# A change to a kernel

A Trainium2 kernel in raw Bass. Each change is traced through the code before it is run; then its result is given, and at the end why.

## The inputs

From the reference program:

~~~python
kernel_name = 'mk_hybrid_d2_jaxref_r8_3f3c28'
~~~

The reference program's inputs, by name, type and shape:

~~~text
L0_attn_a_x: float32 [4, 1024, 128]
L0_attn_a_W_in: float32 [128, 128]
L0_attn_a_b_in: float32 [128]
L0_attn_a_log_A: float32 [16, 8]
L0_attn_a_B_p: float32 [16, 8]
L0_attn_a_C_p: float32 [16, 8]
L0_attn_a_W_out: float32 [128, 128]
L0_attn_a_b_out: float32 [128]
L0_attn_a_gamma: float32 [128]
L0_attn_a_beta: float32 [128]
L0_attn_b_Wq: float32 [128, 128]
L0_attn_b_bq: float32 [128]
L0_attn_b_Wk: float32 [128, 128]
L0_attn_b_bk: float32 [128]
L0_attn_b_Wv: float32 [128, 128]
L0_attn_b_bv: float32 [128]
L0_ffn_gate: float32 [128, 8]
L0_ffn_experts_w1: float32 [8, 128, 512]
L0_ffn_experts_w2: float32 [8, 512, 128]
L0_ffn_experts_w3: float32 [8, 128, 512]
L1_attn_a_Wq: float32 [128, 128]
L1_attn_a_bq: float32 [128]
L1_attn_a_Wk: float32 [128, 128]
L1_attn_a_bk: float32 [128]
L1_attn_a_Wv: float32 [128, 128]
L1_attn_a_bv: float32 [128]
L1_attn_a_Wp: float32 [128, 128]
L1_attn_a_bp: float32 [128]
L1_attn_a_rel_bias_table: float32 [32, 16]
L1_attn_b_w_qkv: float32 [128, 3072]
L1_attn_b_w_out: float32 [1024, 128]
L1_attn_b_ln_g: float32 [128]
L1_attn_b_ln_b: float32 [128]
L1_attn_b_mem_beta: float32 [1, 16, 1, 1]
L1_ffn_w_router: float32 [128, 4]
L1_ffn_w_v: float32 [4, 128, 1024]
L1_ffn_w_proj: float32 [4, 512, 128]
~~~

## The kernel

This version passes the check below. Parts that the changes do not touch are left out, as marked.

~~~python
from contextlib import ExitStack
import concourse.bass as bass
from concourse import mybir
F32 = mybir.dt.float32
U32 = mybir.dt.uint32
I32 = mybir.dt.int32
ALU = mybir.AluOpType
ACT = mybir.ActivationFunctionType
AX_X = mybir.AxisListType.X
P = 128
BATCH, SEQ = 4, 1024
NT = BATCH * SEQ // P
CT = 4
CHUNK = CT * P
# ... lines 15 to 19 left out
    def sb(self, name, shape, dt=F32):
        return self.ctx.enter_context(self.nc.sbuf_tensor(f"{self.prefix}_{name}", shape, dt))
    def ps(self, name, shape, dt=F32):
# ... lines 23 to 45 left out
def bl(ap, n):
    return ap.unsqueeze(2).to_broadcast([ap.shape[0], ap.shape[1], n])
# ... lines 48 to 73 left out
        last = nc.vector.bn_stats(raw[:, k, :], tile_of(g.X, c * CT + k))
    ch.link(last)
    for k in range(CT):
        last = nc.vector.bn_aggr(g.mv4[:, k, :], raw[:, k, :])
    ch.link(last)
    return nc.vector.tensor_copy(g.MV[:, bass.ds(c * CT, CT), :], g.mv4[:])
def ssm_layer(nc, g, x, w_in_t, b_in, log_a, b_p, c_p, w_out_t, b_out, gamma, beta):
    with ExitStack() as ctx:
# ... lines 82 to 101 left out
        made, params_turned, params_ready, e_ready, setup = (s.sem(n) for n in ("made", "params_turned", "params_ready", "e_ready", "setup"))
# ... lines 103 to 110 left out
        with nc.Block() as block:
# ... lines 112 to 123 left out
            def _(pool):
                nc.gpsimd.memset(g.ident[:], 0.0).then_inc(made, 1)
# ... lines 126 to 142 left out
            def _(act):
# ... lines 144 to 163 left out
                def copy_turned(c):
# ... lines 165 to 167 left out
                    nc.scalar.activation(xt[:, c % 2, :], ps_t[c % 2][:], ACT.Copy).then_inc(xt_ready, 1)
# ... lines 169 to 211 left out
            def _(pe):
# ... lines 213 to 229 left out
                def output(c):
                    pe.wait_ge(y_ready, c + 1)
                    for k in range(CT):
                        last = nc.tensor.matmul(ps_o[c % 2][:, k, :], y[:, c % 2, k * P:k * P + P], woc[:], start=False, stop=True,
                                                skip_group_check=True)
# ... lines 235 to 237 left out
                nc.tensor.transpose(ps_o[1][:, 0, 0:4], params[:], g.ident[0:4, 0:4]).then_inc(params_turned, 1)
# ... lines 239 to 256 left out
            def _(dve):
# ... lines 258 to 272 left out
                def constants():
# ... lines 274 to 281 left out
                    nc.vector.tensor_copy(decay[:], cols[:, 4:5].to_broadcast([P, CHUNK])).then_inc(setup, 1)
                    dve.wait_ge(setup, 5)
                def scan(c):
# ... lines 285 to 289 left out
                    first = 0.0 if c % 2 == 0 else y[:, 0, CHUNK - 1:CHUNK]
                    nc.vector.tensor_tensor_scan(y[:, c % 2, :], decay[:], bh[:, c % 2, :], first, ALU.mult, ALU.add).then_inc(y_ready, 1)
# ... lines 292 to 351 left out
def expert_layer(nc, g, name, experts, top, weights, gate_w, up_of, down, result=None):
# ... lines 353 to 356 left out
    SLOTS = K + E - 1
# ... lines 358 to 362 left out
    with ExitStack() as ctx:
# ... lines 364 to 371 left out
        first = s.sb("first", [P, NT])
# ... lines 373 to 379 left out
        tiles, done, start = s.sb("tiles", [P, E]), s.sb("done", [P, E]), s.sb("start", [P, E])
# ... lines 381 to 388 left out
        sums, codes = s.sb("sums", [P, top, SLOTS]), s.sb("codes", [P, top, SLOTS])
        held, past_mid, tok, second, spare = (s.sb(n, [P, SLOTS]) for n in ("held", "past_mid", "tok", "second", "spare"))
# ... lines 391 to 401 left out
        ps = s.ps("ps", [P, 8, 512])
# ... lines 403 to 409 left out
        S = {n: s.sem(n) for n in names}
# ... lines 411 to 422 left out
        with nc.Block() as block:
            @block.sync
            def _(sp):
# ... lines 426 to 435 left out
                if result is not None:
                    for c in range(NC_):
                        if pool_adds(c):
                            sp.wait_ge(S["x_ready"], c + 1 if top == 2 else c // 2 + 1)
# ... lines 440 to 444 left out
            def _(pool):
# ... lines 446 to 469 left out
                pool.sem_inc(S["made"], 1)
# ... lines 471 to 488 left out
                for c in range(NC_):
                    if pool_adds(c):
# ... lines 491 to 500 left out
                        nc.gpsimd.tensor_tensor(xc, xc, got[:, top - 1, c * CT:c * CT + CT, :], ALU.add).then_inc(S["x_ready"], 1)
            @block.scalar
            def _(act):
# ... lines 504 to 506 left out
                nc.scalar.activation(gate_wide[:, 0:E], gate_w[:], ACT.Copy).then_inc(S["gate_ready"], 1)
                def logits_copied(b):
                    act.wait_ge(S["lg_ready"], 4 * b + 4)
                    nc.scalar.activation(turned_lg[:, b, :], ps[:, 4 + b, :], ACT.Copy).then_inc(S["lg_copied"], 1)
                for c in range(NC_):
# ... lines 512 to 514 left out
                    nc.scalar.activation(xt[:, c % 4, :], ps[:, c % 4, :], ACT.Copy).then_inc(S["xt_ready"], 1)
# ... lines 516 to 519 left out
                nc.scalar.activation(later_bf[:], later[:], ACT.Copy).then_inc(S["later_ready"], 1)
# ... lines 521 to 528 left out
                def turned_rows(n):
                    act.wait_ge(S["x_turned"], n + 1)
                    nc.scalar.activation(xst[:, n % 2, :], ps[:, 4, 0:P], ACT.Copy).then_inc(S["xst_ready"], 1)
# ... lines 532 to 536 left out
                def up_weights(n):
                    e = nc.values_load(table_e[0:1, n:n + 1], engines=(mybir.EngineType.Activation,), min_val=0, max_val=E - 1,
                                       skip_runtime_bounds_check_because="table_e counts the experts that end before a slot and is cut at E - 1 by VectorE")
                    if n >= WS:
                        act.wait_ge(S["u_ready"], n - WS + 1)
                    nc.scalar.activation(up_w[:, n % WS, :], up_of(e), ACT.Copy).then_inc(S["up_copied"], 1)
# ... lines 543 to 560 left out
            def _(pe):
# ... lines 562 to 604 left out
                def turn_rows(n):
# ... lines 606 to 608 left out
                    nc.tensor.transpose(ps[:, 4, 0:P], xs[:, n % XS, :], g.ident[:]).then_inc(S["x_turned"], 1)
# ... lines 610 to 627 left out
                for n in range(SLOTS):
# ... lines 629 to 635 left out
                    up(n, CHUNK, 2 + n % 2).then_inc(S["u_ready"], 1)
# ... lines 637 to 644 left out
            def _(dve):
# ... lines 646 to 712 left out
                nc.vector.tensor_copy(token_at[:], tok[:]).then_inc(S["table_ready"], 1)
# ... lines 714 to 717 left out
                nc.vector.tensor_tensor(result_at[:], tok[:], spare[:], ALU.add).then_inc(S["place_ready"], 1)
# ... lines 719 to 723 left out
                def hidden(n):
                    dve.wait_ge(S["silu_ready"], n + 1)
                    dve.wait_ge(S["u_ready"], n + 1)
# ... lines 727 to 750 left out
                def measure(c):
                    if pool_adds(c):
                        dve.wait_ge(S["x_ready"], c + 1 if top == 2 else c // 2 + 1)
# ... lines 754 to 768 left out
def landmark_layer(nc, g, wq, bq, wk, bk, wv, bv):
# ... lines 770 to 775 left out
    with ExitStack() as ctx:
# ... lines 777 to 783 left out
        nmx, sums, rs = s.sb("nmx", [P, NT, 2]), s.sb("sums", [P, NT, 2]), s.sb("rs", [P, NT, 2])
# ... lines 785 to 792 left out
        loaded, made, spread = (s.sem(n) for n in ("loaded", "made", "spread"))
# ... lines 794 to 802 left out
        with nc.Block() as block:
# ... lines 804 to 834 left out
            def _(act):
                nc.scalar.activation(std[:], g.MV[:, :, 1], ACT.Sqrt, bias=g.eps[:, 0:1]).then_inc(std_ready, 1)
                def copy_xt(c):
                    act.wait_ge(turned, c + 1)
                    nc.scalar.activation(xt[:, c // 2 % 2, c % 2, :], ps_o[:].rearrange("p a b -> p (a b)"), ACT.Copy).then_inc(xt_ready, 1)
# ... lines 840 to 846 left out
                def copy_eqt(k):
# ... lines 848 to 851 left out
                    nc.scalar.activation(eqt[:, b % 2, h * CT:h * CT + CT, :], ps_t[:], ACT.Copy).then_inc(eqt_ready, 1)
# ... lines 853 to 864 left out
            def _(pe):
# ... lines 866 to 879 left out
                def sum_tile(n):
# ... lines 881 to 892 left out
                    nc.tensor.transpose(ps_t[:, n % CT, :], eq[:, n % 4, :], g.ident[:]).then_inc(summed, 1)
# ... lines 894 to 915 left out
                nc.tensor.matmul(ps_sum[:, 1, 0:3 * P], g.ones[0:1, :], brow[:].rearrange("p a b -> p (a b)"), start=True, stop=True).then_inc(spread, 1)
# ... lines 917 to 943 left out
            def _(dve):
# ... lines 945 to 947 left out
                for c in range(AHEAD):
# ... lines 949 to 952 left out
                    if c == 0:
                        dve.wait_ge(spread, 1)
                        nc.vector.tensor_copy(bias[:], ps_sum[:, 1, 0:3 * P]).then_inc(spread, 1)
                dve.wait_ge(spread, 2)
# ... lines 957 to 1017 left out
def causal_layer(nc, g, wq, bq, wk, bk, wv, bv, wp, bp, table, wq_sw, bq_sw, wk_sw, bk_sw, rope, onehot):
    H, D = 16, 8
# ... lines 1020 to 1135 left out
    with ExitStack() as ctx:
# ... lines 1137 to 1157 left out
        pt = s.sb("pt", [P, 8, CHUNK])
        ysb, yrs = s.sb("ysb", [P, 2, CHUNK]), s.sb("yrs", [P, TB, G4])
        yy = s.sb("yy", [P, TB, P])
        oT = s.sb("oT", [P, SEQ])[:]
# ... lines 1162 to 1167 left out
        ps = s.ps("ps", [P, 8, 512])
# ... lines 1169 to 1187 left out
        st_ready, bias_added, p_ready, pv_done = (s.sem(n) for n in ("st_ready", "bias_added", "p_ready", "pv_done"))
# ... lines 1189 to 1200 left out
        with nc.Block() as block:
            @block.sync
            def _(sp):
# ... lines 1204 to 1223 left out
                def stack(u):
# ... lines 1225 to 1229 left out
                    heads = slice(gr * G4, gr * G4 + G4)
                    q_rows = dram_pieces[0][b % 2].rearrange("a d h t -> (a d) h t")[:, heads]
                    k_rows = dram_pieces[1][b % 2].rearrange("d c h t -> (d c) h t")[:, heads]
                    sp.dma_start(stacks[0:KD, u % 3, 0], q_rows.unsqueeze(1).to_broadcast([NP * D, NP, G4, SEQ])).then_inc(stacks_loaded[u % 3], 16)
                    for a in range(NP):
                        sp.dma_start(stacks[a * NP * D:(a + 1) * NP * D, u % 3, 1], k_rows).then_inc(stacks_loaded[u % 3], 16)
# ... lines 1236 to 1244 left out
                sp.dma_start(dram_toeplitz, bass.AP(dram_bias.tensor, P - 1, [[384, H], [-1, P], [1, W2]])).then_inc(toeplitz_stored, 16)
# ... lines 1246 to 1248 left out
            def _(pool):
# ... lines 1250 to 1257 left out
                nc.gpsimd.memset(vp[:, :, :, :, D:D + 1], 1.0).then_inc(filled, 1)
# ... lines 1259 to 1292 left out
            def _(act):
                nc.scalar.activation(norm_std[:], g.MV[:, :, 1], ACT.Sqrt, bias=g.eps[:, 0:1]).then_inc(std_ready, 1)
                def turn_bias(gr, n):
                    heads = slice(gr * G4 // 2, gr * G4 // 2 + G4 // 2)
                    turned = slot_row(n).rearrange("p (h r w) -> p r h w", r=2, w=W2)
                    act.wait_ge(slot_filled, n + 1)
                    nc.scalar.activation(bias_kp[:, 0, heads], turned[:, 0], ACT.Copy).then_inc(bias_copied, 1)
                    nc.scalar.activation(bias_kd[:, heads], turned[:, 1], ACT.Copy).then_inc(bias_copied, 1)
                    act.wait_ge(bias_rest1, gr + 1)
                    nc.scalar.activation(bias_kp[:, 1, heads], bias_rest[:, gr], ACT.Copy).then_inc(bias2, 1)
                def turn_x(b, n):
                    act.wait_ge(slot_filled, n + 1)
                    nc.scalar.activation(xt[:], slot_row(n), ACT.Copy).then_inc(xt_ready, 1)
                    act.wait_ge(xt_ready, b + 1)
                    act.sem_inc(slot_free[n % 2], 1)
                def split(b, side, part):
# ... lines 1309 to 1312 left out
                    for h, cols in enumerate(halves_of(b)):
                        if part == 0:
                            act.wait_ge(full_ready, projected(b, side, (h + 1) * len(parts_of(b)) // len(halves_of(b)) - 1))
                            nc.scalar.activation(piece[:, 0, cols], full[:, cols], ACT.Copy).then_inc(piece1, 1)
                        if part == 2:
                            act.wait_ge(rest1, pieces_made(b, side, h))
                            nc.scalar.activation(piece[:, 1, cols], full[:, cols], ACT.Copy).then_inc(piece2, 1)
                def values(b, n):
                    act.wait_ge(slot_filled, n + 1)
                    nc.scalar.activation(vp[:, b % 2, :, :, 0:D], slot(n).rearrange("p a (t h d) -> p (a t) h d", t=CT, d=D), ACT.Copy).then_inc(vp_ready, 1)
                    act.wait_ge(vp_ready, b + 1)
                    act.sem_inc(slot_free[n % 2], 1)
                def scores(u, bi, j0):
                    lo, mid, hi = span(*blocks[bi])
                    c0 = blocks[bi][0] * CHUNK
                    for j in range(j0, j0 + 2):
# ... lines 1329 to 1337 left out
                        nc.scalar.activation(pt[:, i % 8, lo - c0:hi - c0], ps[:, tile_bank(i), lo - c0:hi - c0], ACT.Exp, scale=SCALE).then_inc(p_ready, 1)
                def copy_y(u, bi):
# ... lines 1340 to 1343 left out
                    nc.scalar.activation(ysb[:, k % 2, :], ps[:, 7, :], ACT.Copy).then_inc(y_copied, 1)
                def turn_y(b, n):
                    act.wait_ge(slot_filled, n + 1)
                    nc.scalar.activation(oT, slot_row(n), ACT.Copy).then_inc(oT_ready, 1)
# ... lines 1348 to 1351 left out
            def _(pe):
# ... lines 1353 to 1356 left out
                nc.tensor.transpose(ps[:, S0, 0:5], brows[:], g.ident[0:5, 0:5]).then_inc(brows_turned, 1)
                pe.wait_ge(table_loaded, 16 * 2)
                pe.wait_ge(filled, 2)
                nc.tensor.matmul(ps[0:H, 0, 0:384], table_sb[:, :], pick_sb, start=True, stop=True).then_inc(slot_filled, 1)
# ... lines 1361 to 1405 left out
                def lower(u, n):
                    pe.wait_ge(m_ready, u + 1)
                    claim(n)
                    nc.tensor.transpose(slot_row(n)[0:ROWS, 0:P], m_all[:], g.ident[:]).then_inc(slot_filled, 1)
                def scores(u, bi, j0):
# ... lines 1411 to 1419 left out
                    for j in range(j0, j0 + 2):
                        i = u * NS + bi * G4 + j
                        if i >= NSB:
                            pe.wait_ge(p_ready, i - NSB + 1)
# ... lines 1424 to 1430 left out
                def products(u, bi):
# ... lines 1432 to 1440 left out
                    for j in range(G4):
                        i = u * NS + bi * G4 + j
                        pe.wait_ge(p_ready, i + 1)
                        nc.tensor.matmul(ps[32 * j:32 * j + D + 1, 7, lo - c0:hi - c0], vp[:, b % 2, kt, gr * G4 + j, :], pt[:, i % 8, lo - c0:hi - c0],
                                         start=(kt == 0), stop=(kt == 4 * q4 + 3), skip_group_check=True).then_inc(pv_done, 1)
# ... lines 1446 to 1457 left out
                def out(b, n):
                    pe.wait_ge(oT_ready, b + 1)
                    claim(n)
                    for h in range(2):
                        for k in range(CT):
                            last = nc.tensor.matmul(slot(n)[:, h, k * P:k * P + P], oT[:, h * CHUNK + k * P:h * CHUNK + k * P + P], w[:, 5, :],
# ... lines 1464 to 1468 left out
            def _(dve):
                ch = Chain(dve, chain)
                nc.vector.tensor_copy(ident_bf[:], g.ident[:]).then_inc(ident_ready, 1)
# ... lines 1472 to 1474 left out
                def turn_x(b, n):
                    if b == 0:
# ... lines 1477 to 1480 left out
                        nc.vector.tensor_copy(bias_rows, ps[0:H, 0, 0:384]).then_inc(bias_made, 1)
# ... lines 1482 to 1486 left out
                        nc.vector.tensor_copy(bv_wide[:], bv_col.to_broadcast([P, P])).then_inc(bv_spread, 1)
# ... lines 1488 to 1521 left out
                def turn_bias(gr, n):
                    heads = slice(gr * G4 // 2, gr * G4 // 2 + G4 // 2)
                    turned = slot_row(n).rearrange("p (h r w) -> p r h w", r=2, w=W2)
                    dve.wait_ge(bias_copied, 2 * gr + 2)
                    nc.vector.tensor_tensor(bias_rest[:, gr], turned[:, 0], bias_kp[:, 0, heads], ALU.subtract).then_inc(bias_rest1, 1)
# ... lines 1527 to 1529 left out
                    nc.vector.tensor_tensor(bias_kp[:, 2, heads], bias_rest[:, gr], bias_kp[:, 1, heads], ALU.subtract).then_inc(bias_split, 1)
# ... lines 1531 to 1571 left out
                def gather_y(u, n):
# ... lines 1573 to 1577 left out
                    ch.link(nc.vector.reciprocal(yrs[:], turned[:, :, :, D]))
                    nc.vector.tensor_tensor(yy[:, :, gr * G4 * D:gr * G4 * D + G4 * D].rearrange("p t (j d) -> p t j d", d=D),
                                            turned[:, :, :, 0:D], yrs[:].unsqueeze(3).to_broadcast([P, TB, G4, D]), ALU.mult).then_inc(yy_ready, 1)
                    dve.wait_ge(yy_ready, u + 1)
                    dve.sem_inc(slot_free[n % 2], 1)
                def out(b, n):
# ... lines 1584 to 1589 left out
                    if b == BATCH - 1:
# ... lines 1591 to 1600 left out
def memory_layer(nc, g, wq, wk, wv, w_out, ln_g, ln_b, mem_beta, rope):
    H, D, SEG = 16, 64, 32
    W = SEQ // SEG
    QH = 4
    NQ = H // QH
    PB = QH // 2
    SCALE = D ** -0.5
    E1 = D + 1
    PR, NU, SC = 0, PB * E1, 2 * PB * E1
    UP, OT = 4, 192
    N = W * NQ
    LEARNED = N - NQ
    GROUP = 4 * NQ
    with ExitStack() as ctx:
        s = Scope(nc, ctx, "im")
        norm = Norm(nc, g, s)
        w2 = s.sb("w2", [P, 2, H // 2, P])
        wv_s = s.sb("wv", [P, H * D])
        wo = s.sb("wo", [P, H // 2, P])
        lncol = s.sb("lncol", [P, 2])
        cs = s.sb("cs", [P, 2, SEG])
        mask = s.sb("mask", [P, PB, SEG])
        gate = s.sb("gate", [P, 3, H])
        xn = s.sb("xn2", [P, 2, CT, P])
        XT = s.sb("xt_all", [P, W, BATCH * SEG])
        ee, rr, below = s.sb("ee", [P, 4 * P]), s.sb("rr", [P, 4 * P]), s.sb("below", [P, 4 * P])
        t1, t2, mates = s.sb("t1", [P, 4 * P]), s.sb("t2", [P, 2, 4 * P]), s.sb("mates", [P, 2, 4 * P])
        rope_qk = s.sb("rope_qk", [P, 2, 2 * PB, P])
        el = s.sb("el", [P, 3, 2 * PB, P])
        mem = s.sb("mem", [P, NQ, BATCH, PB, E1])
        lift = s.sb("lift", [P, NQ, 2, QH * D])
        uu = s.sb("uu", [P, 2, QH, E1])
# ... lines 1633 to 1640 stand in the diff
        raw = s.sb("raw", [P, BATCH, 6])
        ps = s.ps("ps", [P, 8, 512])
        b_qk, b_lift = ps[:, 2, :], ps[:, 3, :]
        b_up = ps[:, UP:UP + BATCH, 0:PB * E1]
        b_ot = ps[:, UP:UP + PB, OT:OT + P]
# ... lines 1646 to 1652 stand in the diff
        def both_banks(first, width):
            return ps[:, 0:2, first:first + width]
        def pairs(ap):
            return ap.rearrange("p (e k) d -> p e k d", e=2)
        def over(ap, n):
            return ap.rearrange("p (e k) -> p e k", e=2).unsqueeze(3).to_broadcast([P, 2, PB, n])
        def sorted_heads(ap):
            return ap.rearrange("p (k e) d -> p e k d", e=2)
        prev_view, num_view = (both_banks(c, PB * E1).rearrange("p e (k d) -> p e k d", k=PB) for c in (PR, NU))
        score_view = both_banks(SC, PB * SEG)
        def values_of(j):
            return lift[:, j % NQ, 0].rearrange("p (h d) -> p h d", h=QH)
        parts = [(i, PB * q) for i in range(W // 4) for q in range(NQ)]
        products, added_in, stats_in = {}, {}, {}
        for p, (i, first) in enumerate(parts):
            for b in range(BATCH):
                slot = GROUP * (i + 1) + 4 + (2 * first + b) // (1 if i < W // 4 - 2 else 2)
                if i == W // 4 - 1:
                    slot = N + 1 + first // PB
                products.setdefault(slot, []).append((p, b))
            added_in[slot + 1] = p
            if p % NQ == NQ - 1 and i < W // 4 - 1:
                for b in range(BATCH):
                    stats_in[slot + 2 + b] = (i, b)
        adds_by = [sum(at <= k for at in added_in) for k in range(N + 7)]
        def idle(*_):
            pass
        with nc.Block() as block:
            @block.sync
            def _(sp):
# ... lines 1683 to 1690 left out
                for k in range(N):
# ... lines 1692 to 1697 left out
            def _(pool):
                nc.gpsimd.memset(mask[:], 0.0).then_inc(S["made"], 1)
                for b in range(BATCH):
                    pool.wait_ge(S["made"], b + 1)
                    nc.gpsimd.affine_select(out=mask[32 * b:32 * b + 32], in_=mask[32 * b:32 * b + 32], compare_op=ALU.is_ge, fill=-1.0e30,
                                            base=0, pattern=[[0, PB], [-1, SEG]], channel_multiplier=1).then_inc(S["made"], 1)
                pool.wait_ge(S["made"], 5)
                nc.gpsimd.memset(mem[:], 0.0).then_inc(S["made"], 1)
                pool.wait_ge(S["made"], 6)
                nc.gpsimd.memset(mem[:, :, :, :, D:E1], -1.0e-6).then_inc(S["made"], 1)
# ... lines 1708 to 1732 stand in the diff
                    pool.wait_ge(S["ab_used"], k + 1)
                    pool.wait_ge(mates_ready[k % 2], 32 * (k // 2 + 1))
                    nc.gpsimd.tensor_tensor(rope_qk[:, k % 2].rearrange("p a b -> p (a b)"), t1[:], mates[:, k % 2, :], ALU.subtract).then_inc(S["rope_ready"], 1)
                def features(k):
                    pool.wait_ge(S["below_exp"], k + 1)
                    if k >= 3:
                        pool.wait_ge(S["recalled"], k - 2)
                    nc.gpsimd.tensor_tensor(el[:, k % 3].rearrange("p a b -> p (a b)"), ee[:], rr[:], ALU.add).then_inc(S["el_ready"], 1)
                for k in range(N + 3):
# ... lines 1742 to 1748 stand in the diff
            def _(act):
                norm.act_std(act)
                act.wait_ge(S["rows_loaded"], 32)
                for c in range(2 * BATCH):
                    b, h = c // 2, c % 2
                    act.wait_ge(S["turned"], c + 1)
                    nc.scalar.activation(XT[:, h * 16:h * 16 + 16, b * SEG:b * SEG + SEG], ps[:, 2 + c % 2, :].rearrange("p (w t) -> p w t", t=SEG), ACT.Identity,
                                         scale=lncol[:, 0:1], bias=lncol[:, 1:2]).then_inc(S["xt_ready"], 1)
                act.wait_ge(S["gate_loaded"], 16)
                nc.scalar.activation(gate[:, 1, :], gate[:, 0, :], ACT.Exp, scale=-1.0)
                nc.scalar.activation(gate[:, 2, :], gate[:, 0, :], ACT.Exp).then_inc(S["g_ready"], 1)
                def copy_out(j):
                    act.wait_ge(S["weighed"], j + 1)
                    w, q = j // NQ, j % NQ
                    if j >= 2 * GROUP and j % GROUP == 0:
                        act.wait_ge(S["out_ready"], 4 * NQ * (j // GROUP - 1))
                    nc.scalar.activation(oT[:, w // 4 % 2, q * PB:q * PB + PB, :, w % 4, :], b_ot.rearrange("p n (b t) -> p n b t", t=SEG), ACT.Copy).then_inc(S["ot_copied"], 1)
                def features(k):
                    act.wait_ge(S["proj_ready"], k + 1)
                    if k:
                        act.wait_ge(S["el_ready"], k)
                    nc.scalar.activation(below[:], b_qk, ACT.Relu, scale=-1.0).then_inc(S["below_ready"], 1)
                    nc.scalar.activation(rr[:], b_qk, ACT.Relu).then_inc(S["er_ready"], 1)
                    act.wait_ge(S["below_ready"], k + 1)
                    nc.scalar.activation(ee[:], below[:], ACT.Exp, scale=-1.0).then_inc(S["below_exp"], 1)
                def recall(j):
                    act.wait_ge(S["nm_ready"], j + 1)
                    if j:
                        act.wait_ge(S["pn_ready"], j)
                    for h in range(QH):
                        last = nc.scalar.activation(pe_[:, h, :], s1[:, h, :], ACT.Exp, bias=nm[:, h:h + 1], accum_out=sm[:, j % 2, h:h + 1])
                    last.then_inc(S["p_ready"], 1)
                def lift_out(k):
                    act.wait_ge(S["lift_ready"], k + 1)
                    if k >= NQ:
                        act.wait_ge(S["weighed"], k - NQ + 1)
                    nc.scalar.activation(lift[:, k % NQ].rearrange("p a b -> p (a b)"), b_lift, ACT.Copy).then_inc(S["lifted"], 1)
                for k in range(-1, N + 5):
                    if 0 <= k - 4 < N:
                        copy_out(k - 4)
                    if 0 <= k < N:
                        lift_out(k)
                    if k + 1 < N:
                        features(k + 1)
                    if 0 <= k - 2 < N:
                        recall(k - 2)
            @block.tensor
            def _(pe):
                def for_heads(fn):
                    for blk in range(PB):
                        for b in range(BATCH):
                            for parity in range(2):
                                last = fn(slice(D * parity, D * parity + D), parity, blk, b, slice(SEG * b, SEG * b + SEG))
                    return last
                def score(j):
                    r = j % 2
                    pe.wait_ge(S["rope_ready"], j + 1)
                    if j:
                        pe.wait_ge(S["m1_ready"], j)
                    for_heads(lambda half, bank, blk, b, tok: nc.tensor.matmul(ps[tok, bank, SC + blk * SEG:SC + blk * SEG + SEG], rope_qk[half, r, blk, tok], rope_qk[half, r, PB + blk, tok],
                                                                               start=True, stop=True, skip_group_check=True)).then_inc(S["scored"], 1)
                def weigh(j):
                    pe.wait_ge(S["m1_ready"], j + 1)
                    if LEARNED:
# ... lines 1813 to 1825 stand in the diff
                    if j >= NQ:
                        pe.wait_ge(S["mem_ready"], j - NQ + 1)
                    for_heads(lambda half, bank, blk, b, tok: nc.tensor.matmul(ps[tok, bank, PR + blk * E1:PR + blk * E1 + E1], el[half, r, PB + blk, tok], mem[half, q, b, blk, :],
                                                                               start=True, stop=True, skip_group_check=True))
                def num(j):
                    q, r = j % NQ, j % 3
                    for_heads(lambda half, bank, blk, b, tok: nc.tensor.matmul(ps[tok, bank, NU + blk * E1:NU + blk * E1 + E1], el[half, r, blk, tok], mem[half, q, b, blk, :],
                                                                               start=True, stop=True, skip_group_check=True)).then_inc(S["recalled"], 1)
                def lift_values(k):
                    q = k % NQ
                    if k:
                        pe.wait_ge(S["lifted"], k)
                    nc.tensor.matmul(b_lift[:, 0:QH * D], XT[:, k // NQ, :], wv_s[:, q * QH * D:(q + 1) * QH * D], start=True, stop=True)
                def project(k):
                    q = k % NQ
# ... lines 1841 to 1843 left out
                    x = XT[:, k // NQ, :]
                    for i in range(2):
                        for n in range(PB):
                            c = (i * PB + n) * P
                            last = nc.tensor.matmul(b_qk[:, c:c + P], w2[:, i, q * PB + n, :], x, start=True, stop=True)
                    last.then_inc(S["proj_ready"], 1)
                def product(k, p, b):
                    i, first = parts[p]
                    pe.wait_ge(S["ot_copied"], GROUP * i + 3 * NQ + first // PB + 1)
                    pe.wait_ge(S["mem_ready"], min(k - 3, LEARNED))
                    if p:
                        pe.wait_ge(S["x_ready"], p)
                    for f in range(first, first + PB):
                        last = nc.tensor.matmul(b_out[:, b // 2, b % 2, :], oT[:, i % 2, f, b].rearrange("p s t -> p (s t)"), wo[:, f, :], start=(f == first), stop=(f == first + PB - 1))
                    last.then_inc(S["out_ready"], 1)
                def learn(j):
                    r = j % 2
                    pe.wait_ge(S["u_ready"], j + 1)
                    pe.wait_ge(S["lifted"], j + 1)
                    if j:
                        pe.wait_ge(S["mem_ready"], j)
                        pe.wait_ge(S["ot_copied"], j)
                    if adds_by[j + 3]:
                        pe.wait_ge(S["x_ready"], adds_by[j + 3])
                    keys = lift[:, j % NQ, 1].rearrange("p (n f) -> p n f", f=P)
                    for blk in range(PB):
                        for parity in range(2):
                            half = slice(D * parity, D * parity + D)
                            for b in range(BATCH):
                                tok = slice(SEG * b, SEG * b + SEG)
                                nc.tensor.matmul(b_up[half, b, blk * E1:blk * E1 + E1], keys[tok, blk, half], uu[tok, r, PB * parity + blk, :],
                                                 start=True, stop=False, skip_group_check=True)
                            for b in range(BATCH):
                                tok = slice(SEG * b, SEG * b + SEG)
                                last = nc.tensor.matmul(b_up[half, b, blk * E1:blk * E1 + D], keys[tok, blk, half], values_of(j)[tok, 2 * blk + parity, :],
                                                        start=False, stop=True, skip_group_check=True)
                    last.then_inc(S["upd_ready"], 1)
                def lift_keys(k):
                    pe.wait_ge(S["el_ready"], k + 1)
# ... lines 1883 to 1889 stand in the diff
                        pe.wait_ge(S["xt_ready"], c - 1)
                    for n in range(CT):
                        last = nc.tensor.transpose(ps[:, 2 + c % 2, n * P:n * P + P], xn[:, c % 2, n, :], g.ident[:])
                    last.then_inc(S["turned"], 1)
                pe.wait_ge(S["xt_ready"], 2 * BATCH)
                pe.wait_ge(S["loaded"], 80)
                for k in range(-1, N + 5):
                    if 0 <= k - 2 < N:
                        score(k - 2)
                        prev(k - 2)
                    if 0 <= k < N:
                        lift_values(k)
                    if 0 <= k - 4 < N:
                        weigh(k - 4)
                    if 0 <= k - 2 < N:
                        num(k - 2)
                    if 0 <= k < N:
                        lift_keys(k)
                    if k + 1 < N:
# ... lines 1909 to 1914 left out
            def _(dve):
                norm.dve_rstd(dve)
                for c in range(2 * BATCH):
                    if c >= 2:
                        dve.wait_ge(S["turned"], c - 1)
                    for n in range(CT):
                        t = c * CT + n
# ... lines 1922 to 1928 stand in the diff
                nc.vector.reciprocal(share[:], gate[:, 2, :]).then_inc(S["share_ready"], 1)
                dve.wait_ge(S["loaded"], 80)
                seg = lambda ap: ap.rearrange("p (n t) -> p n t", t=SEG)
                tab = lambda i: bc(cs[:, i, :], 4 * P // SEG)
                def remember(j):
                    dve.wait_ge(S["upd_ready"], j + 1)
                    m = mem[:, j % NQ].rearrange("p b k e -> p b (k e)")
# ... lines 1936 to 1945 left out
                def shares(j):
                    dve.wait_ge(S["p_ready"], j + 1)
                    nc.vector.reciprocal(rs[:], sm[:, j % 2]).then_inc(S["rsum_ready"], 1)
                def scale_p(j):
                    dve.wait_ge(S["rsum_ready"], j + 1)
                    nc.vector.tensor_tensor(pn[:], pe_[:], bl(rs[:], SEG), ALU.mult).then_inc(S["pn_ready"], 1)
# ... lines 1952 to 1958 stand in the diff
                    dve.wait_ge(S["recalled"], j + 1)
                    nc.vector.scalar_tensor_tensor(s1[:].rearrange("p (e k) t -> p e (k t)", e=2), score_view, SCALE, bc(mask[:].rearrange("p k t -> p (k t)"), 2),
                                                   ALU.mult, ALU.add).then_inc(S["s1_ready"], 1)
                    nc.vector.reciprocal(rd[:].rearrange("p (e k) -> p e k", e=2), prev_view[:, :, :, D]).then_inc(S["rd_ready"], 1)
                    dve.wait_ge(S["s1_ready"], j + 1)
                    nc.vector.tensor_reduce(nm[:], s1[:], AX_X, ALU.max, negate=True).then_inc(S["nm_ready"], 1)
                    dve.wait_ge(S["rd_ready"], j + 1)
                    nc.vector.scalar_tensor_tensor(dn[:].rearrange("p (e k) -> p e k", e=2), num_view[:, :, :, D], -1.0e-6,
                                                   gate[:, 1, q * QH:q * QH + QH].rearrange("p (k e) -> p e k", e=2), ALU.add, ALU.mult).then_inc(S["den_ready"], 1)
                    if 2 <= j < LEARNED:
                        dve.wait_ge(S["upd_ready"], j - 1)
                    nc.vector.tensor_tensor(pairs(uu[:, r, :, 0:D]), prev_view[:, :, :, 0:D], over(rd[:], D), ALU.mult).then_inc(S["u_ready"], 1)
                    dve.wait_ge(S["den_ready"], j + 1)
                    nc.vector.reciprocal(dn[:], dn[:]).then_inc(S["dn_ready"], 1)
                    dve.wait_ge(S["dn_ready"], j + 1)
                    if j >= 2:
                        dve.wait_ge(S["weighed"], j - 1)
                    nc.vector.tensor_tensor(sorted_heads(m1[:, r]), num_view[:, :, :, 0:D], over(dn[:], D), ALU.mult).then_inc(S["m1_ready"], 1)
                def add(p):
                    tile = parts[p][0]
                    dve.wait_ge(S["out_ready"], BATCH * (p + 1))
                    if p:
                        dve.wait_ge(S["x_ready"], p)
                    rows = g.X[:, tile:NT:SEQ // P, :].rearrange("p (c d) f -> p c d f", c=2)
                    nc.vector.tensor_tensor(rows, rows, b_out, ALU.add).then_inc(S["x_ready"], 1)
                def row_stats(i, b):
                    dve.wait_ge(S["x_ready"], NQ * (i + 1))
                    nc.vector.bn_stats(raw[:, b, :], g.X[:, i + b * (SEQ // P), :]).then_inc(S["stats"], 1)
                def row_sums(i, b):
                    dve.wait_ge(S["stats"], BATCH * i + b + 1)
                    nc.vector.bn_aggr(g.MV[:, i + b * (SEQ // P), :], raw[:, b, :])
                for k in range(N + 6):
                    if 0 <= k - 4 < LEARNED:
                        remember(k - 4)
                    if k < N:
                        sines(k)
                    if k < N:
                        cosines(k)
                    if 0 <= k - 3 < N:
                        shares(k - 3)
                    if 0 <= k - 3 < N:
                        scale_p(k - 3)
                        turn_p(k - 3)
                    if k in added_in:
                        add(added_in[k])
                    if k - 1 in stats_in:
                        row_sums(*stats_in[k - 1])
                    if k in stats_in:
                        row_stats(*stats_in[k])
                    if 0 <= k - 2 < N:
                        recall(k - 2)
                for b in range(BATCH):
                    row_stats(W // 4 - 1, b)
                for b in range(BATCH):
# ... lines 2013 to 2016 left out
def build(nc, a, out):
    with ExitStack() as ctx:
# ... lines 2019 to 2022 left out
        g.ident, g.ones = s.sb("ident", [P, P]), s.sb("ones", [P, P])
        g.eps, g.iota8 = s.sb("eps", [P, 1]), s.sb("iota8", [P, 8])
        g.stored = s.sem("stored")
        E0, E1 = a["L0_ffn_gate"].shape[1], a["L1_ffn_w_router"].shape[1]
# ... lines 2027 to 2053 left out
        layers = [
            lambda: ssm_layer(nc, g, *(a["L0_attn_a_" + n] for n in ("x", "W_in", "b_in", "log_A", "B_p", "C_p", "W_out", "b_out", "gamma", "beta"))),
# ... lines 2056 to 2069 left out
def shape_constants():
    import math
    import numpy as np
    T, D = 1024, 8
    inv = (1.0 / 10000.0 ** (np.arange(0, D, 2, dtype=np.float32) / D)).astype(np.float32)
# ... lines 2075 to 2096 left out
def kernel(**inputs):
# ... lines 2098 to 2104 left out
    for name in ("Wq", "bq", "Wk", "bk"):
        m = _np.asarray(inputs["L1_attn_a_" + name])
        laid["L1_attn_a_" + name + "_swapped"] = m.reshape(m.shape[:-1] + (16, 2, 4))[..., ::-1, :].reshape(m.shape)
# ... lines 2108 to 2114 left out
    for name in laid:
        arr = _np.ascontiguousarray(laid[name])
        arrays[f"in_{name}_dram"] = arr
        aps[name] = nc.dram_tensor(f"in_{name}_dram", arr.shape, _mybir.dt.from_np(arr.dtype), kind="ExternalInput").ap()
# ... lines 2119 to 2122 left out
~~~

## The check

Each version is built for the chip and then run in the instruction-level simulator with its race detector on. The run must end, and the outputs must be finite and agree with the reference within bounds. A version can fail by a data race, a semaphore race, a deadlock, NaN or inf, wrong values, a read of memory that it has not written, or a refusal by the build. The simulator fills memory that was never written with NaN and refuses most reads of bytes that still belong to an earlier tile.

## Change 1, to the kernel above

~~~diff
--- before.py
+++ after.py
@@ -1633,8 +1633,8 @@
         rd, dn = s.sb("rd", [P, QH]), s.sb("dn", [P, QH])
         s1 = s.sb("s1", [P, QH, SEG])
         pe_, pn, pt = s.sb("pe_", [P, QH, SEG]), s.sb("pn", [P, QH, SEG]), s.sb("pt", [P, QH, SEG])
-        pt_e = s.sb("pt_e", [P, 2, QH, BATCH, SEG])
-        own, share, own_g = s.sb("own", [P, BATCH, SEG]), s.sb("share", [P, H]), s.sb("own_g", [P, NQ, QH, BATCH, SEG])
+        pt_g = s.sb("pt_g", [P, 2, QH, SEG])
+        share, sorted_share = s.sb("share", [P, H]), s.sb("sorted_share", [P, NQ, QH])
         nm, sm, rs = s.sb("nm", [P, QH]), s.sb("sm", [P, 2, QH]), s.sb("rs", [P, QH])
         m1 = s.sb("m1", [P, 2, QH, D])
         oT = s.sb("ot", [P, 2, H // 2, BATCH, 4, SEG])
@@ -1646,7 +1646,7 @@
         b_out = ps[:, UP + 2:UP + 4, OT:OT + 2 * P].rearrange("p c (d f) -> p c d f", f=P)
         names = ("rows_loaded", "gate_loaded", "loaded", "made", "g_ready", "setup", "xn_ready", "turned", "xt_ready", "proj_ready", "t2_ready", "mates_even", "mates_odd",
                  "ab_used", "below_ready", "er_ready", "below_exp", "el_ready", "rope_ready", "lift_ready", "lifted", "scored", "recalled", "s1_ready", "rd_ready", "nm_ready",
-                 "u_ready", "den_ready", "dn_ready", "m1_ready", "p_ready", "share_ready", "own_gated", "rsum_ready", "pn_ready", "pt_ready", "pte_ready",
+                 "u_ready", "den_ready", "dn_ready", "m1_ready", "p_ready", "share_ready", "share_sorted", "rsum_ready", "pn_ready", "pt_ready", "ptg_ready",
                  "upd_ready", "mem_ready", "weighed", "ot_copied", "out_ready", "x_ready", "stats")
         S = {n: s.sem(n) for n in names}
         mates_ready = (S["mates_even"], S["mates_odd"])
@@ -1708,25 +1708,16 @@
                 pool.wait_ge(S["made"], 7)
                 nc.gpsimd.memset(uu[:, :, :, D:E1], -1.0).then_inc(S["made"], 1)
                 pool.wait_ge(S["made"], 8)
-                nc.gpsimd.memset(own[:], 0.0).then_inc(S["made"], 1)
-                for b in range(BATCH):
-                    pool.wait_ge(S["made"], 9 + b)
-                    nc.gpsimd.memset(own[SEG * b:SEG * b + SEG, b, :], 1.0).then_inc(S["made"], 1)
-                pool.wait_ge(S["made"], 13)
                 pool.wait_ge(S["share_ready"], 1)
                 for q in range(NQ):
-                    for e in range(2):
-                        shape = [P, PB, BATCH, SEG]
-                        gated = nc.gpsimd.tensor_tensor(own_g[:, q, e * PB:e * PB + PB], own[:].unsqueeze(1).to_broadcast(shape),
-                                                        share[:, q * QH + e:q * QH + QH:2].unsqueeze(2).unsqueeze(3).to_broadcast(shape), ALU.mult)
-                gated.then_inc(S["own_gated"], 1)
-                pool.wait_ge(S["own_gated"], 1)
-                def spread(j):
+                    gated = nc.gpsimd.tensor_copy(sorted_share[:, q].rearrange("p (e k) -> p k e", e=2), share[:, q * QH:q * QH + QH].rearrange("p (k e) -> p k e", e=2))
+                gated.then_inc(S["share_sorted"], 1)
+                pool.wait_ge(S["share_sorted"], 1)
+                def gate_p(j):
                     pool.wait_ge(S["pt_ready"], j + 1)
                     if j >= 2:
                         pool.wait_ge(S["weighed"], j - 1)
-                    shape = [P, QH, BATCH, SEG]
-                    nc.gpsimd.tensor_tensor(pt_e[:, j % 2], pt[:].unsqueeze(2).to_broadcast(shape), own_g[:, j % NQ], ALU.mult).then_inc(S["pte_ready"], 1)
+                    nc.gpsimd.tensor_tensor(pt_g[:, j % 2], pt[:], bl(sorted_share[:, j % NQ], SEG), ALU.mult).then_inc(S["ptg_ready"], 1)
                 def rotate(k):
                     if k >= 2:
                         pool.wait_ge(S["scored"], k - 1)
@@ -1742,7 +1733,7 @@
                     if k < N:
                         features(k)
                     if 0 <= k - 3 < N:
-                        spread(k - 3)
+                        gate_p(k - 3)
                     if k < N:
                         rotate(k)
             @block.scalar
@@ -1813,13 +1804,15 @@
                         pe.wait_ge(S["mem_ready"], min(j + 1, LEARNED))
                     if j:
                         pe.wait_ge(S["ot_copied"], j)
-                    pe.wait_ge(S["pte_ready"], j + 1)
+                    pe.wait_ge(S["ptg_ready"], j + 1)
                     for n in range(PB):
                         nc.tensor.matmul(ps[:, UP + n, OT:OT + P], m1[:, j % 2, 2 * n:2 * n + 2, :].rearrange("p h d -> p (h d)"), g.ident[:], start=True, stop=False, skip_group_check=True)
                     for n in range(PB):
-                        for e in range(2):
-                            last = nc.tensor.matmul(ps[D * e:D * e + D, UP + n, OT:OT + P], values_of(j)[:, 2 * n + e, :], pt_e[:, j % 2, PB * e + n].rearrange("p b t -> p (b t)"),
-                                                    start=False, stop=True, skip_group_check=True)
+                        for b in range(BATCH):
+                            tok = slice(SEG * b, SEG * b + SEG)
+                            for e in range(2):
+                                last = nc.tensor.matmul(ps[D * e:D * e + D, UP + n, OT + SEG * b:OT + SEG * b + SEG], values_of(j)[tok, 2 * n + e, :], pt_g[tok, j % 2, PB * e + n, :],
+                                                        start=False, stop=True, skip_group_check=True)
                     last.then_inc(S["weighed"], 1)
                 def prev(j):
                     q, r = j % NQ, j % 3
@@ -1883,7 +1876,7 @@
                     for n in range(PB):
                         last = nc.tensor.transpose(b_lift[:, QH * D + n * P:QH * D + n * P + P], el[:, k % 3, PB + n, :], g.ident[:])
                     last.then_inc(S["lift_ready"], 1)
-                pe.wait_ge(S["made"], 13)
+                pe.wait_ge(S["made"], 8)
                 for c in range(2 * BATCH):
                     pe.wait_ge(S["xn_ready"], c + 1)
                     if c >= 2:
@@ -1922,7 +1915,7 @@
                         last = nc.vector.tensor_scalar(xn[:, c % 2, n, :], g.X[:, t, :], g.MV[:, t, 0:1], norm.RS[:, t:t + 1], ALU.subtract, ALU.mult)
                     last.then_inc(S["xn_ready"], 1)
                 dve.wait_ge(S["g_ready"], 1)
-                dve.wait_ge(S["made"], 13)
+                dve.wait_ge(S["made"], 8)
                 nc.vector.tensor_scalar(gate[:, 1, :], gate[:, 1, :], 1.0, -1.0, ALU.add, ALU.mult)
                 nc.vector.tensor_scalar_add(gate[:, 2, :], gate[:, 2, :], 1.0).then_inc(S["setup"], 1)
                 dve.wait_ge(S["setup"], 1)
@@ -1952,7 +1945,7 @@
                 def turn_p(j):
                     dve.wait_ge(S["pn_ready"], j + 1)
                     if j:
-                        dve.wait_ge(S["pte_ready"], j)
+                        dve.wait_ge(S["ptg_ready"], j)
                     nc.vector.transpose(pt[:].rearrange("p a b -> p (a b)"), pn[:].rearrange("p a b -> p (a b)")).then_inc(S["pt_ready"], 1)
                 def recall(j):
                     q, r = j % NQ, j % 2
~~~

### Trace

1. The hunks in order.
- H1: `pt_e`, `own`, `own_g` go; `pt_g` [P,2,4,32] and `sorted_share` [P,4,4] come; `share` stays.
- H2: semaphores `own_gated`, `pte_ready` become `share_sorted`, `ptg_ready`.
- H3: the five `own` memsets and their `made` increments go; four GpSimd `tensor_copy` fill `sorted_share`; `spread` becomes `gate_p`, writing `pt_g[:, j % 2]`.
- H4: the pool loop calls `gate_p(k - 3)`.
- H5: `weigh` waits on `ptg_ready`; the second matmul group is split per batch `b` with `tok`, into banks UP + n (4, 5), columns OT + 32b.
- H6, H7: TensorE and VectorE wait for `made` 8, not 13.
- H8: `turn_p` waits on `ptg_ready`.

2. The count of `made`. Mask memset 1, four `affine_select` 2 to 5, `mem` memset 6, `mem` column 7, `uu` memset 8. Before: `own` memset 9, four more 10 to 13, which agrees with the old 13. Now the last increment is the eighth. Each increment is issued only after the pool waits for the previous value, so 8 is met only by the `uu` memset. The removed waits were `made` 9 to 13, all tied to `own`. Both new waits on 8 are met and cover `mask`, `mem`, `uu`.

3. `sorted_share`. Pool waits `share_ready` 1, raised by `reciprocal(share[:], gate[:, 2, :])`. VectorE reaches that line after `made` 8, which the pool has already raised, so no cycle forms. Output `(e k) -> p k e`, input `(k e) -> p k e`: `sorted_share[q, 2e + k] = share[4q + 2k + e]`. The old form: `own_g[q, e*PB + k]` used `share[4q + e : 4q + 4 : 2][k]` = `share[4q + e + 2k]`. These match. For q = 0 to 3 all 16 entries are written. Only the last copy increments `share_sorted`. The Trainium skill, GPSIMD Engine Reference, states that the queue is strict FIFO and that core k serves its own 16 partitions; each copy reads and writes the same partitions, and `pool.wait_ge(S["share_sorted"], 1)` precedes the first read in `gate_p`. Operands are SBUF fp32, legal on GpSimd.

4. `gate_p`. Shapes: `pt_g[:, j % 2]` [P,4,32], `pt[:]` [P,4,32], `bl(sorted_share[:, j % NQ], SEG)` [P,4,32]. j = 0 waits `pt_ready` 1, writes slot 0; j = 1 writes slot 1; j = 2 waits `weighed` 1, so weigh(0) has finished reading slot 0. j = 127 (N = 128) waits `pt_ready` 128 and `weighed` 126, slot 1. `turn_p(j)` waits `ptg_ready` j before overwriting `pt`. `weigh(j)` waits `ptg_ready` j + 1. One increment per j. The order closes on those waits.

5. Values of H5. Old: the contraction ran over 128 partitions with `pt_e[p, h, b, t] = pt[p, h, t] * own[p, b] * share`, so column block b received only partitions 32b to 32b + 31. New: lhsT `values_of(j)[tok, 2n + e, :]` is [32, 64], rhs `pt_g[tok, ..]` is [32, 32], output [64, 32] at partitions 64e, columns 192 + 32b. Both operands start at partition 32b. The arithmetic is the same. The first group, `start=True`, writes all 128 partitions, columns 192 to 319 of bank 4 + n, and sets their bits; nothing with `start=True` stands between it and the second group on the TensorE queue. Every `start=False` matmul therefore accumulates onto the m1 term.

6. The neighbours on TensorE in H5. K = 32 with operands at partition 32b makes each matmul row tile b. Issue order for n = 0, all into bank 4:
- b = 0, e = 0: row tile 0, partitions 0 to 63, columns 192 to 223.
- b = 0, e = 1: row tile 0, partitions 64 to 127.
- b = 1, e = 0: row tile 32, partitions 0 to 63, columns 224 to 255.
- b = 1, e = 1: row tile 32, partitions 64 to 127.
- b = 2 and b = 3: row tiles 64 and 96, columns 256 to 319, the same two partition halves.
Then n = 1 repeats this in bank 5.
Do two row tiles write one bank and quadrant with nothing between them? (b = 0, e = 0) and (b = 1, e = 0) both write quadrants 0 and 1 of bank 4, with one matmul between them and no wait. The Trainium skill, TensorE: Matmul & The Clock Gate, states that matmuls in distinct row groups run concurrently, starting about 4 ns apart; they start and end in program order, but they overlap. The Trainium skill, PSUM — Partial Sum Buffer, states that different row tiles cannot access one bank at the same time, that software must synchronize them, and that such writes into one bank and quadrant raise the collision error at four or more fp32 columns. Here each write has 32 columns. Disjoint columns do not help, since the guard is by bank and quadrant. No semaphore wait stands inside the loop; the only increment is `weighed` on `last`.

7. Does the passing code hold the same arrangement, which would weaken step 6? In `for_heads` the row tile is `half` = 64·parity and the bank is `parity`: two row tiles, banks 0 and 1. In `learn` the row tile is `tok` and the output is `b_up[half, b, ..]`, bank 4 + b: one bank per row tile in each run of four. The next run in `learn` returns to each bank with the same row tile. The old `weigh` contracted over all 128 rows, paying for the block mask `own` to do so. So the passing code keeps concurrent row tiles in separate banks everywhere printed, and the new loop is the first to put four in one bank.

8. Remaining places. The reader `copy_out(j)` waits `weighed` j + 1, raised by the final matmul, and `weigh` waits `ot_copied` j before rewriting; both are unchanged. SBUF shrinks. No name `own`, `own_g` or `pt_e` remains in the printed lines. Lines left out in `rotate`, `remember` and `project` are not touched by the diff.

9. Weighing. Semaphore counts, initial writes, shapes and values close in steps 2 to 5. The one fault is step 6: from weigh(0), at k = 4, row tiles 0, 32, 64 and 96 write bank 4, then bank 5, in the same quadrants with no synchronization. It recurs on each of 128 trips. The printed lines show a PSUM bank conflict between unordered TensorE writes. The forecast is failure as a data race at the first `weigh`; a refusal at build for the same conflict ranks second, a pass third.

Verdict before the run: it fails with a data race (chance of passing: 22 in 100).

### Result

The version failed with a data race.

~~~text
PsumBankConflict: PSUM bank conflict (core 0): PE WRITE(im_ps) and the earlier PE WRITE(im_ps) both use PSUM bank 4, partitions 0-31, and nothing orders them: the earlier instruction is PE instruction #6633 and engine PE is only synchronized with PE instructions through #6597. PSUM collision: two Tensor Engine matmuls from different row tiles (stationary operands at SBUF partitions 0 and 32, tiling mode 32x64) write the same PSUM bank quadrant (partitions 0-63 and 0-63) without ordering. The PE array runs different row tiles of one tiling mode concurrently; on trn2 this is NRT error 1004 (PSUM_COLLISION) at 4 or more fp32 columns per matmul and silently wrong sums at 1-2 columns.
Prior Instruction I-34172 :  PE Matmult out=[dt.float32@im_ps_set+2240:[[4096, 64], [1, 32]]] in=[dt.float32@im_pt_g_set:[[256, 32], [1, 32]], dt.float32@im_lift_set:[[2048, 32], [1, 64]]] start_tensor_calc=False stop_tensor_calc=True tile_size=(32, 64) tile_position=(0, 0) 
Current Instruction I-34174 :  PE Matmult out=[dt.float32@im_ps_set+2272:[[4096, 64], [1, 32]]] in=[dt.float32@im_pt_g_set+8192:[[256, 32], [1, 32]], dt.float32@im_lift_set+65536:[[2048, 32], [1, 64]]] start_tensor_calc=False stop_tensor_calc=True tile_size=(32, 64) tile_position=(32, 0) 
~~~

## Trying a fix

Step 6 found it: im_ps+2240 and +2272 are b = 0 and b = 1 in bank 4, row tiles 0 and 32; PE is synchronized only through #6597, before the earlier write #6633. Repair: issue each batch for both banks, then wait on its completed matmuls before the next row tile.

~~~diff
--- before.py
+++ after.py
@@ -1648,5 +1648,5 @@
                  "ab_used", "below_ready", "er_ready", "below_exp", "el_ready", "rope_ready", "lift_ready", "lifted", "scored", "recalled", "s1_ready", "rd_ready", "nm_ready",
                  "u_ready", "den_ready", "dn_ready", "m1_ready", "p_ready", "share_ready", "share_sorted", "rsum_ready", "pn_ready", "pt_ready", "ptg_ready",
-                 "upd_ready", "mem_ready", "weighed", "ot_copied", "out_ready", "x_ready", "stats")
+                 "upd_ready", "mem_ready", "batch_weighed", "weighed", "ot_copied", "out_ready", "x_ready", "stats")
         S = {n: s.sem(n) for n in names}
         mates_ready = (S["mates_even"], S["mates_odd"])
@@ -1808,10 +1808,14 @@
                     for n in range(PB):
                         nc.tensor.matmul(ps[:, UP + n, OT:OT + P], m1[:, j % 2, 2 * n:2 * n + 2, :].rearrange("p h d -> p (h d)"), g.ident[:], start=True, stop=False, skip_group_check=True)
-                    for n in range(PB):
-                        for b in range(BATCH):
-                            tok = slice(SEG * b, SEG * b + SEG)
+                    for b in range(BATCH):
+                        tok = slice(SEG * b, SEG * b + SEG)
+                        if b:
+                            pe.wait_ge(S["batch_weighed"], (BATCH - 1) * j + b)
+                        for n in range(PB):
                             for e in range(2):
                                 last = nc.tensor.matmul(ps[D * e:D * e + D, UP + n, OT + SEG * b:OT + SEG * b + SEG], values_of(j)[tok, 2 * n + e, :], pt_g[tok, j % 2, PB * e + n, :],
                                                         start=False, stop=True, skip_group_check=True)
+                        if b < BATCH - 1:
+                            last.then_inc(S["batch_weighed"], 1)
                     last.then_inc(S["weighed"], 1)
                 def prev(j):
~~~

Each call adds three increments; the waits in call j are 3j + 1, 3j + 2 and 3j + 3, each met by the batch just issued. Between calls, `ot_copied` and `mem_ready` order `weigh` against itself and against `learn`. The accumulate bits and columns are unchanged. One more semaphore is needed, and its total is not printed. The main remaining risk is a second fault that the early stop hid, such as left-out call positions around `learn`. Chance of passing: 88 in 100.

The patched version passed the check.

The run shows that the reordered loop with its three waits per `weigh` no longer meets the reported conflict and that the check passes; the patched version was not run on a chip. The patch cures the fault and keeps the change's gating and its split per batch. It gives up the overlap of the four row tiles and holds a batch's bank-4 writes for the previous batch's bank-5 writes too. The forecast's doubt about call positions was a guess at left-out lines. The printed lines show no other place to mend.

## Why change 1 failed

The rule is the one that step 6 takes from the PSUM page: different row tiles may not write one PSUM bank and quadrant at the same time, and queue order on TensorE does not keep them apart. With 32 columns per matmul a chip would likely report error 1004 (not run). The old loop contracted over all 128 partitions in each matmul, so it had no separate row tiles; that protected these lines before the change.

The trace in hindsight. The forecast of failure was right, and step 6 decided it. Step 9's ranking is settled too: the build accepted the kernel and the simulator reported the conflict. Two details are off: the strict FIFO that step 3 credits to the GPSIMD page is on the PSUM page, and step 8 speaks of lines left out in `rotate`, whose lines are all printed. Step 3's claim that VectorE reaches the reciprocal without a cycle rested partly on left-out lines; the run got past it. The failing run stopped at the conflict, so it did not test step 5's values. The patched version, which keeps the operands and columns of step 5, ended with outputs within bounds.

To carry over. When a full-depth matmul is split into matmuls whose operands start at different partitions, here 0, 32, 64 and 96, list the PSUM bank and quadrants each one writes. Different row tiles of one tiling mode must not write the same quadrant of one bank without a wait for the earlier tile's matmuls to complete or an explicit drain between them, even where their columns are disjoint.
